# A change to a kernel

A Trainium2 kernel in raw Bass. Each change is traced through the code before it is run; then its result is given, and at the end why.

## The inputs

From the reference program:

~~~python
kernel_name = 'mk_gnn_ffn_d1_gnn_r32_0bfe18'
~~~

The reference program's inputs, by name, type and shape:

~~~text
x: float32 [3125, 256]
src: int32 [50000]
dst: int32 [50000]
edge_weight: float32 [50000]
L0_ffn_gate_w: float32 [256, 16]
L0_ffn_gate_b: float32 [16]
L0_ffn_w1: float32 [16, 256, 512]
L0_ffn_b1: float32 [16, 512]
L0_ffn_w2: float32 [16, 512, 256]
L0_ffn_b2: float32 [16, 256]
L0_ffn_gamma: float32 [256]
L0_ffn_beta: float32 [256]
~~~

## The kernel

This version passes the check below. Parts that the changes do not touch are left out, as marked.

~~~python
from contextlib import ExitStack
import concourse.bass as bass
from concourse import mybir
F32 = mybir.dt.float32
F32R = mybir.dt.float32r
BF16 = mybir.dt.bfloat16
I32 = mybir.dt.int32
U32 = mybir.dt.uint32
ALU = mybir.AluOpType
ACT = mybir.ActivationFunctionType
AX = mybir.AxisListType
P = 128
# ... lines 13 to 16 left out
        self.N, self.D, self.EDGES, self.E, self.F = n, d, e, experts, f
        self.CH = -(-n // P)
        self.FULL = n // P
        self.REST = n - self.FULL * P
        self.T = -(-e // P)
        self.TG = -(-self.T // P)
        self.LO = 160
        self.HI = self.CH * P // self.LO
        self.CW = P // self.HI
        self.W = -(-n // self.CW)
        self.M = self.CW * self.HI
# ... lines 28 to 33 left out
        self.NB = -(-steps // (self.BATCH * self.WINS)) * self.WINS
# ... lines 35 to 39 left out
        self.TB = 2 * P
        self.MT = (2 * n + experts * (self.TB - 1)) // self.TB
        self.MT += self.MT % 2
def rows_of(x, s):
    return (x[0:s.FULL * P, :].rearrange("(c p) d -> p c d", p=P), x[s.FULL * P:s.N, :])
# ... lines 45 to 53 left out
def phase_tables(nc, s, x, src, dst, ew, hf, x1, tab):
    with ExitStack() as ctx:
        def sb(name, shape, dt=F32):
            return ctx.enter_context(nc.sbuf_tensor(name, shape, dt))
        def sem(name):
            return ctx.enter_context(nc.semaphore(name))
        TG, ST, M, CW, CH, B = s.TG, s.STEPS, s.M, s.CW, s.CH, s.BATCH
# ... lines 61 to 81 left out
        rel = sb("rel", [P, ST])
# ... lines 83 to 88 stand in the diff
        std = sb("std", [P, CH])
        fix = sb("fix", [P, CH])
        rstd = sb("rstd", [P, CH])
        shift = sb("shift", [P, CH])
# ... lines 93 to 107 left out
        key_ready = sem("tab_key_ready")
        stats_ready = sem("stats_ready")
# ... lines 110 to 112 left out
        block = ctx.enter_context(nc.Block())
        head = (TG - 1) * P * P
        rows = s.EDGES // P - (TG - 1) * P
        rest = s.EDGES % P
        @block.sync
        def _(sp):
            for dram, tile in ((dst, dst_i), (src, src_i), (ew, val)):
                sp.dma_start(tile[:, 0:TG - 1, :],
                             dram[0:head].rearrange("(g p e) -> p g e", p=P, e=P)).then_inc(edges_in, 16)
            sp.wait_ge(cleared, 3)
            for dram, tile in ((dst, dst_i), (src, src_i), (ew, val)):
                sp.dma_start(tile[0:rows, TG - 1, :],
                             dram[head:head + rows * P].rearrange("(p e) -> p e", e=P)).then_inc(edges_in, 16)
                sp.dma_start(tile[rows:rows + 1, TG - 1, 0:rest],
                             dram[head + rows * P:s.EDGES].rearrange("(p e) -> p e", p=1)).then_inc(edges_in, 16)
            full, tail = rows_of(x, s)
            sp.dma_start(hf[:, 0:s.FULL, :], full).then_inc(x_in, 16)
            sp.wait_ge(cleared, 4)
            sp.dma_start(hf[0:s.REST, s.FULL, :], tail).then_inc(x_in, 16)
            sp.dma_start(x1[:, 0:s.FULL, :], full).then_inc(x1_in, 16)
            sp.wait_ge(cleared, 5)
            sp.dma_start(x1[0:s.REST, s.FULL, :], tail).then_inc(x1_in, 16)
            sp.wait_ge(x1_in, 32)
        @block.gpsimd
        def _(pool):
            g = nc.gpsimd
            kw = dict(allow_small_or_imprecise_dtypes=True)
            for t in (dst_i, src_i, val, hf, x1):
                g.memset(t[:, t.shape[1] - 1, :], 0).then_inc(cleared, 1)
# ... lines 142 to 149 stand in the diff
            for c in range(0, CH, 2):
                g.tensor_scalar(hf[:, c, :], hf[:, c, :], rstd[:, c:c + 1], shift[:, c:c + 1], ALU.mult, ALU.add)
        @block.scalar
        def _(act):
            a = nc.scalar
            def copy_expanded(q):
                for k in range(2):
                    act.wait_ge(expanded, 3 + 2 * q + k)
                    a.activation(tab.marks[:, 1 + q, k * H2:(k + 1) * H2], ps_e[:, (2 + 2 * q + k) % 6, 0:H2],
                                 ACT.Copy).then_inc(copied, 1)
            copy_expanded(0)
            copy_expanded(1)
            act.wait_ge(mv_ready, 1)
            a.activation(std[:], mv[:, :, 1], ACT.Sqrt).then_inc(std_ready, 1)
            copy_expanded(2)
            copy_expanded(3)
            act.wait_ge(rstd_ready, 2)
            act.wait_ge(x_in, 32)
            for c in range(1, CH, 2):
                a.activation(hf[:, c, :], hf[:, c, :], ACT.Identity, bias=shift[:, c:c + 1], scale=rstd[:, c:c + 1])
        @block.vector
        def _(dve):
            v = nc.vector
            count = [0]
            def link(ins):
                count[0] += 1
                ins.then_inc(link_dve, 1)
                dve.wait_ge(link_dve, count[0])
# ... lines 178 to 222 left out
            v.tensor_tensor(rstd[:], rstd[:], fix[:], ALU.mult).then_inc(rstd_ready, 1)
            dve.wait_ge(rstd_ready, 1)
            v.scalar_tensor_tensor(shift[:], mv[:, :, 0], -1.0, rstd[:], ALU.mult, ALU.mult).then_inc(rstd_ready, 1)
            by_batch = win_of[0:1, :].rearrange("p (b j) -> p b j", j=B)
# ... lines 227 to 232 stand in the diff
            link(v.tensor_tensor(slot[:].rearrange("p (b j) -> p b j", j=B), by_batch,
                                 base.unsqueeze(2).broadcast_to([1, s.NB, B]), ALU.subtract))
# ... lines 235 to 265 left out
def phase_layers(nc, s, tab, a_dram, hf, x1, moments, win, consts):
    with ExitStack() as ctx:
        def sb(name, shape, dt=F32):
            return ctx.enter_context(nc.sbuf_tensor(name, shape, dt))
        def sem(name):
            return ctx.enter_context(nc.semaphore(name))
        B, M, CW, NB, LO, WINS = s.BATCH, s.M, s.CW, s.NB, s.LO, s.WINS
        BANKS, PER = 4, s.PER_BANK
        WIDE = PER * LO
        PAIRS = B // 2
# ... lines 276 to 278 left out
        ident = sb("ident_c", [P, P])
        third_b = sb("third_b", [P, 2, B])
        none = sb("none", [P, 512], BF16)
        tabs = sem("tabs")
        third_read = sem("third_read")
        third_ready = sem("third_ready")
        key_ready = sem("key_hot_ready")
# ... lines 286 to 288 left out
        padded = sem("padded")
        const_ready = sem("const_ready")
        PARTS = [slice(p, min(p + 32, M)) for p in range(0, M, 32)]
        stored = [sem(f"stored_{n}") for n in range(len(PARTS))]
        CH, D, G, PASSES = s.CH, s.D, s.GROUP, s.PASSES
        SPR = PASSES * CH
        RING = 5
        NBANK = 8
        SHIFT = 20
# ... lines 298 to 303 stand in the diff
        halves = sb("halves", [P, G, 2, D])
        squares = sb("squares", [P, D])
# ... lines 306 to 321 left out
        scaled = sem("scaled")
        summed = sem("summed")
# ... lines 324 to 334 stand in the diff
        def steps(b):
            return slice(b * B, (b + 1) * B) if isinstance(b, int) else bass.DynSlice(b * B, B)
# ... lines 337 to 352 left out
        def users_before(w, r):
            at = w * G + r
            for back in range(1, PASSES * G + 1):
                other = (at - back) % (PASSES * G)
                if banks[other // G][other % G] == banks[w][r]:
                    return at - back + 1
        def chunks(w):
# ... lines 360 to 369 stand in the diff
                for n, part in enumerate(PARTS):
                    if late(b, 1):
# ... lines 372 to 378 stand in the diff
            def load(layer, j):
                w, k = j % SPR // CH, j % CH
                step = layer * SPR + j
                if not isinstance(step, int) or step >= RING:
                    sp.wait_ge(low_split, step - (RING - 1))
                sp.dma_start(a_raw[:, j % RING, :],
                             a_dram.rearrange("i (c n) l -> (i c) (n l)", c=s.CW)[
                                 k * P:(k + 1) * P, w * G * P:(w + 1) * G * P]).then_inc(loaded[j % RING], 16)
            for b in range(NB - len(LAST)):
                store(b, b % WINS)
                if A_AFTER <= b < A_AFTER + RING:
                    k = b - A_AFTER
                    for done in stored:
                        sp.wait_ge(done, 16 * written(k))
                    load(0, k)
            for j in range(RING, SPR + RING):
# ... lines 395 to 403 stand in the diff
            for j in range(RING, SPR):
                load(s.LAYERS - 1, j)
        @block.gpsimd
# ... lines 407 to 421 stand in the diff
            g.memset(consts.all_ones, 1.0).then_inc(const_ready, 1)
            g.memset(consts.ones_b, 1.0).then_inc(const_ready, 1)
# ... lines 424 to 431 left out
            g.iota(consts.e_part, pattern=[[0, 1]], base=0, channel_multiplier=1, **kw)
            g.iota(consts.t_row, pattern=[[1, MT]], base=0, channel_multiplier=0, **kw)
# ... lines 434 to 440 stand in the diff
                if late(b, 2):
                    act.wait_ge(multiplied, b - 1)
                    act.wait_ge(third_ready, (b - 1) * BY_ACT)
                nc.scalar.activation(third_b[:, u, :], tab.marks[:, 4, steps(b)], ACT.Copy).then_inc(third_read, 1)
                act.wait_ge(third_read, b + 1)
                act.wait_ge(key_ready, b + 1)
                for j in range(2 * DVE_PAIRS, B):
                    nc.scalar.activation(key_w[:, u, 2, j // 2, :, j % 2], key_hot[:, u, j // 2, :, j % 2], ACT.Copy,
                                         scale=third_b[:, u, j:j + 1]).then_inc(third_ready, 1)
# ... lines 450 to 458 left out
            def run(b, i):
                third(b, i % 2)
                if late(b, 1):
                    empty(b - 1, (i - 1) % WINS)
# ... lines 463 to 525 left out
        def _(dve):
            v = nc.vector
            def mark(b, k, wide):
                return tab.marks[:, k, steps(b)].rearrange("p (a q) -> p a q", q=2) \
                    .unsqueeze(2).broadcast_to([P, PAIRS, wide, 2])
            def one_hots(b, u):
# ... lines 532 to 545 stand in the diff
                one_hots(b, u)
                for k in range(3):
                    weigh(b, u, k)
# ... lines 549 to 571 left out
                def link(ins):
                    n[0] += 1
                    ins.then_inc(link_dve, 1)
                    dve.wait_ge(link_dve, layer * (LINKS * PASSES) + n[0])
# ... lines 576 to 640 left out
                slot(s.LAYERS - 1, j, True)
# ... lines 642 to 654 stand in the diff
                    max_val=s.FIELD ** 2 - 1,
# ... lines 656 to 660 left out
                places = [field(j, (BANKS - 1) * 512 + (PER - 1) * LO) for j in range(B)]
                slot = field(B, B * LO)
                pe.wait_ge(hot_ready, (b + 1) * 4)
# ... lines 664 to 675 stand in the diff
            batches(pe, multiply)
            def step(layer, w, c, u, first, last):
# ... lines 678 to 680 left out
                at = slice(c, c + 1) if isinstance(c, int) else bass.DynSlice(c, 1)
# ... lines 682 to 692 left out
            pe.wait_ge(windows_out, NB)
            with pe.Fori(0, s.LAYERS) as layer:
                for w in range(PASSES):
                    for c in range(RING):
                        step(layer, w, c, c, c == 0, False)
                    with pe.Fori(1, CH // RING - 1) as it:
                        for u in range(RING):
# ... lines 700 to 706 stand in the diff
        def sem(name):
            return ctx.enter_context(nc.semaphore(name))
        CH, D, E, MT, F4 = s.CH, s.D, s.E, s.MT, s.F // P
        NS = MT * s.TB // P
        AHEAD = 6
        K2 = 2 * CH
        KD = D // P
        ident, none, ones_b, below = consts.ident, consts.none, consts.ones_b, consts.below
        all_ones, node_id, e_row, e_part = consts.all_ones, consts.node_id, consts.e_row, consts.e_part
        t_row, spare_row, chunk_no = consts.t_row, consts.spare_row, consts.chunk_no
# ... lines 717 to 722 left out
        shift = sb("shift_y", [P, CH])
# ... lines 724 to 729 left out
        top_i = sb("top_i", [P, CH, 8], U32)
# ... lines 731 to 737 stand in the diff
        running = sb("running", [P, E, K2])
# ... lines 739 to 744 left out
        base = sb("base", [P, E])
# ... lines 746 to 754 left out
        lo_hot = sb("lo_hot_s", [P, P, K2], BF16)
        hi_hot = sb("hi_hot_s", [P, NS, K2], BF16)
        hi_no = sb("hi_no_s", [P, 2, NS, K2], BF16)
        slot_part = sb("slot_part", [P, NS])
        slot_chunk = sb("slot_chunk", [P, NS])
        slot_half = sb("slot_half", [P, NS])
        slot_row = sb("slot_row", [P, NS])
# ... lines 762 to 764 left out
        ps_c = ctx.enter_context(nc.psum_tensor("ps_c", [P, 512], F32))
# ... lines 766 to 772 stand in the diff
        shift_ready = sem("shift_ready")
# ... lines 774 to 790 left out
        block = ctx.enter_context(nc.Block())
        @block.sync
        def _(sp):
# ... lines 794 to 801 stand in the diff
                sp.wait_ge(y_odd, (n + 1) * G // 2)
# ... lines 803 to 815 stand in the diff
# ... lines 816 to 818 left out
            def copy_turned(c):
# ... lines 820 to 822 left out
                a.activation(yT[:, c % 4, :, :], ps_y[:, c % 4, 0:KD, :], ACT.Copy).then_inc(turned_even, 1)
# ... lines 824 to 839 left out
        def _(dve):
            v = nc.vector
            n_link = [0]
            def link(ins):
                n_link[0] += 1
                ins.then_inc(link_dve, 1)
                dve.wait_ge(link_dve, n_link[0])
# ... lines 847 to 890 left out
            link(v.tensor_tensor(count_f[:], running[:, :, K2 - 1], prior[:], ALU.subtract))
# ... lines 892 to 900 stand in the diff
# ... lines 901 to 915 left out
            for n, (k, cs) in enumerate(PIECES):
# ... lines 917 to 923 left out
                v.tensor_tensor(hi_no[:, 0, :, js], hi_hot[:, :, js],
                                chunk_no[:, k, cs].unsqueeze(1).broadcast_to([P, NS, C]),
                                ALU.mult).then_inc(split_ready, 1)
# ... lines 927 to 931 left out
            v.tensor_scalar(expert_hot[:], expert_f[:], e_part[:], None, ALU.is_equal).then_inc(hot_ready, 1)
# ... lines 933 to 944 stand in the diff
        def _(pe):
# ... lines 946 to 988 left out
        at = [0]
# ... lines 990 to 995 left out
        E, K2, MT = s.E, 2 * s.CH, s.MT
        NS = MT * s.TB // P
        self.all_ones = take(E * K2, F32)
        self.ident = take(P, F32)
# ... lines 1000 to 1003 left out
        self.spare_row = take(NS, F32)
        self.ones_b = take(P, BF16)
        self.below = take(P, BF16)
        self.none = take(512, BF16)
# ... lines 1008 to 1010 left out
class Routes:
# ... lines 1012 to 1034 stand in the diff
    hid = sb("hid", [P, 2, KF, TB])
    hid_high = sb("hid_high", [P, 2, KF, TB], F32R)
# ... lines 1037 to 1059 stand in the diff
    w_low_ready = [sem(f"w{n}_low_ready") for n in (1, 2)]
# ... lines 1061 to 1069 left out
    y_ready = sem("y_ready")
    def late(t, first):
        return not isinstance(t, int) or t >= first
    def one(t):
        return slice(t, t + 1) if isinstance(t, int) else bass.DynSlice(t, 1)
    def rows(t):
        return slice(t * TB, (t + 1) * TB) if isinstance(t, int) else bass.DynSlice(t * TB, TB)
    def nth(t, u):
        return (t - u) * 8 + 16
# ... lines 1079 to 1089 left out
    def there(t):
        return not isinstance(t, int) or 0 <= t < MT
    @block.sync
    def _(sp):
        def expert(t):
            return bass.DynSlice(sp.value_load(routes.expert[0:1, one(t)], min_val=0, max_val=s.E - 1), 1)
        def load(n, t, u, e):
            dram = (w1, w2)[n]
            if late(t, 2):
                sp.wait_ge(w_low_ready[n], t - 1)
            sp.dma_start(w_raw[n][:, u, :].rearrange("p (k f) -> p k f", f=dram.shape[2]),
# ... lines 1101 to 1107 stand in the diff
            if there(t):
                e = expert(t)
                load(0, t, u, e)
                load(1, t, u, e)
            if there(t - 1):
                load_b2(t - 1, 1 - u, expert(t - 1))
        for t in range(2):
            run(t, t)
        sp.dma_start(bt[:, :], beta.rearrange("(a e) -> a e", a=1).broadcast_to([P, D])).then_inc(bt_in, 16)
# ... lines 1117 to 1122 left out
    @block.gpsimd
# ... lines 1124 to 1136 stand in the diff
                    in_offset=bass.IndirectOffsetOnAxis(
                        ap=routes.token[:, t * HALVES + h:t * HALVES + h + 1], axis=0),
# ... lines 1139 to 1152 stand in the diff
            if t >= 6:
                scatter(t - 6)
            if 8 <= t < 8 + s.CH:
# ... lines 1156 to 1158 left out
                g.tensor_tensor(x1[:, c, :], x1[:, c, :], bt[:], ALU.add).then_inc(x1_ready, 1)
    @block.scalar
    def _(act):
# ... lines 1162 to 1172 left out
        def hidden(t, u):
            if late(t, 2):
                act.wait_ge(hid_ready, (t - 1) * KF)
                act.wait_ge(hid_low_ready, t - 1)
            a.activation(b1_t[:, u, :], routes.b1[:, one(t), :].rearrange("p a f -> p (a f)"),
                         ACT.Copy).then_inc(b1_ready, 1)
            act.wait_ge(b1_ready, t + 1)
            act.wait_ge(first_done, t + 1)
# ... lines 1181 to 1191 stand in the diff
                weights(1, t, u)
            if there(t + 1):
                weights(0, t + 1, 1 - u)
# ... lines 1195 to 1207 stand in the diff
        def weights(n, t, u):
            dve.wait_ge(w_high_ready[n], t + 1)
            v.tensor_tensor(w_low[n][:, u, :], w_raw[n][:, u, :], w_high[n][:, u, :].bitcast(F32),
                            ALU.subtract).then_inc(w_low_ready[n], 1)
        def tokens(t, u):
            dve.wait_ge(x_high_ready, t + 1)
            v.tensor_tensor(x_low[:, u, :, :], ps_x[:, u, :, :], x_high[:, u, :, :].bitcast(F32),
                            ALU.subtract).then_inc(x_low_ready, 1)
        def hidden(t, u):
            dve.wait_ge(hid_ready, (t + 1) * KF)
# ... lines 1218 to 1220 left out
            v.tensor_copy(hid_high[:, u, :, :], hid[:, u, :, :]).then_inc(hid_high_ready, 1)
# ... lines 1222 to 1243 stand in the diff
                weights(1, t, u)
            if there(t + 1):
                weights(0, t + 1, 1 - u)
                tokens(t + 1, 1 - u)
            if there(t):
# ... lines 1249 to 1259 stand in the diff
    @block.tensor
    def _(pe):
        mm = nc.tensor.matmul
# ... lines 1263 to 1271 left out
        def first(t, u):
# ... lines 1273 to 1276 left out
            for f in range(KF):
                n = 0
                for k in range(KD):
                    at = slice(k * F + f * P, k * F + (f + 1) * P)
# ... lines 1281 to 1285 left out
        def second(t, u):
# ... lines 1287 to 1293 stand in the diff
                for f in range(KF):
                    at = slice(f * D, (f + 1) * D)
# ... lines 1296 to 1300 left out
        def run(t, q):
            u = q % 2
            if there(t + 1):
                turn(t + 1, 1 - u, (q + 1) % QUEUE)
            if there(t):
# ... lines 1306 to 1327 stand in the diff
    rstd = sb("rstd_z", [P, CH])
# ... lines 1329 to 1335 stand in the diff
    link_dve = sem("link_z")
    shift_ready = sem("shift_z_ready")
    normalised = sem("normalised")
    scaled = sem("scaled_z")
    done = sem("rows_done")
    stored = sem("rows_stored")
    def rows(c):
# ... lines 1343 to 1368 stand in the diff
            nc.scalar.activation(std[:, r], mv[:, r, 1], ACT.Sqrt).then_inc(std_ready, 1)
            normalise(g)
    @block.vector
    def _(dve):
        v = nc.vector
        n_link = [0]
        def link(ins):
            n_link[0] += 1
            ins.then_inc(link_dve, 1)
            dve.wait_ge(link_dve, n_link[0])
# ... lines 1379 to 1381 left out
        dve.wait_ge(x1_ready, CH)
        def finish(g):
# ... lines 1384 to 1400 stand in the diff
            link(ins)
# ... lines 1402 to 1406 left out
            v.scalar_tensor_tensor(shift[:, r], mv[:, r, 0], -1.0, rstd[:, r],
                                   ALU.mult, ALU.mult).then_inc(shift_ready, 1)
# ... lines 1409 to 1411 left out
class Tables:
    def __init__(self, nc, ctx, s):
# ... lines 1414 to 1428 stand in the diff
        with ExitStack() as nodes:
            moments = nodes.enter_context(nc.sbuf_tensor("moments", [P, s.CH, 6], F32))
            win = nodes.enter_context(nc.sbuf_tensor("win", [P, s.WINS, (s.BATCH + 1) * s.LO], F32))
            consts = RouteConstants(s, win)
            with ExitStack() as stairs:
                tab = Tables(nc, stairs, s)
# ... lines 1435 to 1445 stand in the diff
    import numpy as np
# ... lines 1447 to 1458 left out
~~~

## The check

Each version is built for the chip and then run in the instruction-level simulator with its race detector on. The run must end, and the outputs must be finite and agree with the reference within bounds. A version can fail by a data race, a semaphore race, a deadlock, NaN or inf, wrong values, a read of memory that it has not written, or a refusal by the build. The simulator fills memory that was never written with NaN and refuses most reads of bytes that still belong to an earlier tile.

## Change 1, to the kernel above

~~~diff
--- before.py
+++ after.py
@@ -83,6 +83,7 @@
         slot = sb("slot", [1, ST])
         bank = sb("bank", [1, ST])
         moved = sb("moved", [1, s.NB])
+        fresh = sb("fresh", [1, s.NB])
         fields = sb("fields", [1, s.NB, 2 * s.ROW])
         stats = sb("stats", [P, CH, 6])
         mv = sb("mv", [P, CH, 2])
@@ -142,8 +143,7 @@
             g.iota(tile_id[:], pattern=[[P, TG]], base=0, channel_multiplier=1, **kw).then_inc(iotas, 1)
             g.iota(step_id[:], pattern=[[1, ST]], base=0, channel_multiplier=0, **kw).then_inc(iotas, 1)
             g.memset(ones[:], 1.0).then_inc(iotas, 1)
-            g.iota(tab.key_tab[:, 0:M, :], pattern=[[1, M], [0, 2]], base=0, channel_multiplier=0, **kw)
-            g.memset(tab.key_tab[:, M:P, :], -2.0)
+            g.iota(tab.key_tab[:], pattern=[[1, M], [0, 2]], base=0, channel_multiplier=0, **kw)
             g.iota(tab.lo_tab[:], pattern=[[1, s.LO], [0, 2]], base=0, channel_multiplier=0, **kw)
             pool.wait_ge(rstd_ready, 2)
             pool.wait_ge(x_in, 32)
@@ -227,6 +227,9 @@
             base = by_batch[:, :, 0]
             v.memset(moved[:, 0:1], 0.0)
             link(v.tensor_tensor(moved[:, 1:s.NB], base[:, 1:s.NB], base[:, 0:s.NB - 1], ALU.subtract))
+            link(v.memset(fresh[:, 0:1], 0.0))
+            link(v.tensor_tensor(fresh[:, 1:s.NB], base[:, 1:s.NB], by_batch[:, 0:s.NB - 1, B - 1], ALU.subtract))
+            link(v.scalar_tensor_tensor(moved[:], fresh[:], float(B), moved[:], ALU.mult, ALU.add))
             link(v.memset(fields[:], 0.0))
             v.tensor_scalar(fields[:, :, B], moved[:], float(B), float(s.LO), ALU.min, ALU.mult)
             v.tensor_scalar(tab.base[:], base, float(s.W - 1), None, ALU.min)
@@ -298,6 +301,8 @@
         X_FROM = 8
         A_AFTER = NB - 12
         LAST = {6: NB - 2, 10: NB - 1}
+        PAD_AT = 14
+        PADDING = -(-(CH * P) // CW) - s.W
         a_raw = sb("a_raw", [P, RING, G * P])
         a_high = sb("a_high", [P, RING, G * P], F32R)
         a_low = sb("a_low", [P, RING, G * P], F32R)
@@ -324,11 +329,10 @@
         LINKS = 5
         with ExitStack() as early:
             lo_hot, key_hot, key_w = [early.enter_context(nc.sbuf_tensor(name, shape, BF16)) for name, shape in (
-                ("lo_hot", [P, 2, PAIRS, LO, 2]), ("key_hot", [P, 2, PAIRS, P, 2]), ("key_w", [P, 2, 3, PAIRS, P, 2]))]
+                ("lo_hot", [P, 2, PAIRS, LO, 2]), ("key_hot", [P, 2, PAIRS, M, 2]), ("key_w", [P, 2, 3, PAIRS, M, 2]))]
             ps_w = early.enter_context(nc.psum_tensor("ps_w", [P, 2, BANKS * 512], F32))
         h_both = sb("h_both", [P, CH, 2, D], F32R)
         ps = ctx.enter_context(nc.psum_tensor("ps_rows", [P, NBANK, 2 * D], F32))
-        zeros = a_raw[:].rearrange("p u c -> p (u c)")
         block = ctx.enter_context(nc.Block())
         def late(b, first):
             return not isinstance(b, int) or b >= first
@@ -360,10 +364,6 @@
             return range(w * G, (w + 1) * G)
         @block.sync
         def _(sp):
-            first = s.W * CW
-            sp.wait_ge(tabs, 3)
-            sp.dma_start(a_dram.rearrange("i (c n) l -> (i c) (n l)", c=CW)[first:s.CH * P, :],
-                         zeros[0:s.CH * P - first, :]).then_inc(padded, 16)
             def store(b, i):
                 base = sp.value_load(tab.base[0:1, one(b)], min_val=0, max_val=s.W - 1)
                 sp.wait_ge(windows_out, b + 1)
@@ -372,7 +372,12 @@
                         sp.wait_ge(stored[n], b * 16)
                     sp.dma_start(a_dram[bass.DynSlice(base, B), part, :].rearrange("i p l -> p i l"),
                                  win[part, i, 0:B * LO].rearrange("p (i l) -> p i l", l=LO)).then_inc(stored[n], 16)
-            sp.wait_ge(padded, 16)
+            def pad():
+                for done in stored:
+                    sp.wait_ge(done, 16 * NB)
+                sp.dma_start(a_dram[s.W:s.W + PADDING, :, :].rearrange("i p l -> p i l"),
+                             win[0:M, 0, B * LO:(B + 1) * LO].unsqueeze(1).broadcast_to(
+                                 [M, PADDING, LO])).then_inc(padded, 16)
             def written(k):
                 last = min((k + 1) * P - 1, s.N - 1) // CW
                 return min((s.T - 1 + last) // B + 1, NB)
@@ -395,9 +400,13 @@
                 if j < CH:
                     for done in stored:
                         sp.wait_ge(done, 16 * written(j))
+                if j == CH - 1:
+                    sp.wait_ge(padded, 16)
                 load(0, j)
                 if j in LAST:
                     store(LAST[j], LAST[j] % WINS)
+                if j == PAD_AT:
+                    pad()
             with sp.Fori(1, s.LAYERS - 1) as layer:
                 for j in range(RING, SPR + RING):
                     load(layer, j)
@@ -407,15 +416,13 @@
         def _(pool):
             g = nc.gpsimd
             g.memset(none[:], 0.0).then_inc(tabs, 1)
-            g.memset(zeros[:], 0.0).then_inc(tabs, 1)
             g.memset(win[:, :, B * LO:(B + 1) * LO], 0.0).then_inc(tabs, 1)
             g.memset(ones[:], 1.0).then_inc(tabs, 1)
-            pool.wait_ge(tabs, 4)
+            pool.wait_ge(tabs, 3)
             g.affine_select(out=ident[:], in_=ones[:], pattern=[[1, P]], compare_op=ALU.is_equal,
                             fill=0.0, base=0, channel_multiplier=-1).then_inc(tabs, 1)
             kw = dict(allow_small_or_imprecise_dtypes=True)
-            for done in stored:
-                pool.wait_ge(done, 16 * NB)
+            pool.wait_ge(padded, 16)
             pool.wait_ge(multiplied, NB)
             E, MT, K2 = s.E, s.MT, 2 * s.CH
             NS = MT * s.TB // P
@@ -434,7 +441,7 @@
             g.iota(consts.lo_tab, pattern=[[1, P], [0, K2]], base=0, channel_multiplier=0, **kw)
             g.iota(consts.hi_tab, pattern=[[1, NS], [0, K2]], base=0, channel_multiplier=0, **kw)
             g.iota(consts.chunk_no, pattern=[[CH, 2], [1, CH]], base=1, channel_multiplier=0, **kw)
-            g.iota(consts.spare_row, pattern=[[P, NS]], base=CH * P, channel_multiplier=1, **kw)
+            g.iota(consts.spare_row, pattern=[[P, NS]], base=(2 * CH + 1) * P, channel_multiplier=1, **kw)
         @block.scalar
         def _(act):
             def third(b, u):
@@ -532,14 +539,14 @@
                 if late(b, 2):
                     dve.wait_ge(multiplied, b - 1)
                     dve.wait_ge(third_ready, (b - 1) * BY_ACT)
-                v.tensor_tensor(key_hot[:, u, :, :, :], tab.key_tab[:].unsqueeze(1).broadcast_to([P, PAIRS, P, 2]),
-                                mark(b, 0, P), ALU.is_equal).then_inc(key_ready, 1)
+                v.tensor_tensor(key_hot[:, u, :, :, :], tab.key_tab[:].unsqueeze(1).broadcast_to([P, PAIRS, M, 2]),
+                                mark(b, 0, M), ALU.is_equal).then_inc(key_ready, 1)
                 v.tensor_tensor(lo_hot[:, u, :, :, :], tab.lo_tab[:].unsqueeze(1).broadcast_to([P, PAIRS, LO, 2]),
                                 mark(b, 1, LO), ALU.is_equal).then_inc(hot_ready, 1)
             def weigh(b, u, k):
                 n = DVE_PAIRS if k == 2 else PAIRS
                 dve.wait_ge(key_ready, b + 1)
-                v.tensor_tensor(key_w[:, u, k, 0:n, :, :], key_hot[:, u, 0:n, :, :], mark(b, 2 + k, P)[:, 0:n, :, :],
+                v.tensor_tensor(key_w[:, u, k, 0:n, :, :], key_hot[:, u, 0:n, :, :], mark(b, 2 + k, M)[:, 0:n, :, :],
                                 ALU.mult).then_inc(hot_ready, 1)
             def run(b, i):
                 u = i % 2
@@ -642,13 +649,14 @@
         @block.tensor
         def _(pe):
             mm = nc.tensor.matmul
-            pe.wait_ge(tabs, 5)
+            pe.wait_ge(tabs, 4)
             def multiply(b, i):
                 u = i % 2
                 if late(b, 2):
                     pe.wait_ge(windows_out, b - 1)
+                wide = 16 if late(b, 2) else 512
                 for bank in range(BANKS):
-                    mm(ps_w[:, u, bank * 512:(bank + 1) * 512], none[:, 0:P], none[:, :],
+                    mm(ps_w[:, u, bank * 512:bank * 512 + wide], none[:, 0:P], none[:, 0:wide],
                        start=True, stop=False, skip_group_check=True)
                 words = nc.values_load_multi_w_load_instructions(
                     tab.place[0:1, one(b), :].rearrange("p b w -> p (b w)"), engines=[mybir.EngineType.PE], min_val=0,
@@ -664,12 +672,12 @@
                 pe.wait_ge(third_ready, (b + 1) * BY_ACT)
                 for j in range(B):
                     for k in range(3):
-                        ins = mm(ps_w[:, u, bass.DynSlice(places[j], LO)], key_w[:, u, k, j // 2, :, j % 2],
+                        ins = mm(ps_w[0:M, u, bass.DynSlice(places[j], LO)], key_w[:, u, k, j // 2, :, j % 2],
                                  lo_hot[:, u, j // 2, :, j % 2],
                                  start=False, stop=False, skip_group_check=True)
                 if late(b, 1):
                     pe.wait_ge(windows_out, b)
-                    ins = mm(ps_w[:, u, bass.DynSlice(places[0], LO)], ident[:, :],
+                    ins = mm(ps_w[0:M, u, bass.DynSlice(places[0], LO)], ident[:, 0:M],
                              win[:, (i - 1) % WINS, bass.DynSlice(slot, LO)],
                              start=False, stop=False, skip_group_check=True)
                 ins.then_inc(multiplied, 1)
@@ -700,7 +708,7 @@
                             step(layer, w, it * RING + u, u, False, False)
                     for u in range(RING):
                         step(layer, w, CH - RING + u, u, False, u == RING - 1)
-def phase_route(nc, s, consts, moments, x1, y, gate_w, gate_b, b1, routes, y_dram, z_dram):
+def phase_route(nc, s, consts, moments, x1, y, gate_w, gate_b, b1, routes, y_dram):
     with ExitStack() as ctx:
         def sb(name, shape, dt=F32):
             return ctx.enter_context(nc.sbuf_tensor(name, shape, dt))
@@ -731,7 +739,6 @@
         gap = sb("gap", [P, CH])
         ex = sb("ex", [P, CH])
         den = sb("den", [P, CH])
-        shares = sb("shares", [P, CH, 2])
         choice = sb("choice", [P, 2, CH])
         absent = sb("absent", [P, CH])
         chosen = sb("chosen", [P, E, K2])
@@ -766,7 +773,6 @@
         ps_b = ctx.enter_context(nc.psum_tensor("ps_b", [P, 512], F32))
         consts_in = sem("consts_in")
         link_dve = sem("link_y")
-        shares_ready = sem("shares_ready")
         y_stored = sem("y_stored")
         mv_ready = sem("mv_y_ready")
         std_ready = sem("std_y_ready")
@@ -794,8 +800,7 @@
             sp.dma_start(gw[:, :, :], gate_w.rearrange("(k p) e -> p k e", p=P)).then_inc(consts_in, 16)
             sp.dma_start(gb[:, :], gate_b.rearrange("(a e) -> a e", a=1).broadcast_to([P, E])).then_inc(consts_in, 16)
             sp.dma_start(b1_sb[:, :], b1).then_inc(consts_in, 16)
-            full, tail = rows_of(y_dram[:, 0:D], s)
-            z_full, z_tail = rows_of(z_dram[0:s.N, :], s)
+            full, tail = rows_of(y_dram, s)
             G = s.FULL // 4
             for n in range(4):
                 sp.wait_ge(y_even, -(-(n + 1) * G // 2))
@@ -803,13 +808,7 @@
                 sp.dma_start(full[:, n * G:(n + 1) * G, :], y[:, n * G:(n + 1) * G, :]).then_inc(y_stored, 16)
             sp.wait_ge(y_even, (CH + 1) // 2)
             sp.dma_start(tail, y[0:s.REST, s.FULL, :]).then_inc(y_stored, 16)
-            sp.dma_start(z_full, y[:, 0:s.FULL, :]).then_inc(y_stored, 16)
-            sp.dma_start(z_tail, y[0:s.REST, s.FULL, :]).then_inc(y_stored, 16)
-            full, tail = rows_of(y_dram[:, D:D + 2], s)
-            sp.wait_ge(shares_ready, 2)
-            sp.dma_start(full, shares[:, 0:s.FULL, :]).then_inc(y_stored, 16)
-            sp.dma_start(tail, shares[0:s.REST, s.FULL, :]).then_inc(y_stored, 16)
-            sp.wait_ge(y_stored, 16 * 9)
+            sp.wait_ge(y_stored, 16 * 5)
         @block.scalar
         def _(act):
             a = nc.scalar
@@ -892,9 +891,8 @@
             v.tensor_copy(count_b[:], count_f[:]).then_inc(counts, 1)
             dve.wait_ge(exp_ready, 1)
             link(v.tensor_scalar(den[:], ex[:], 1.0, None, ALU.add))
-            v.reciprocal(shares[:, :, 0], den[:]).then_inc(shares_ready, 1)
-            dve.wait_ge(shares_ready, 1)
-            v.tensor_tensor(shares[:, :, 1], ex[:], shares[:, :, 0], ALU.mult).then_inc(shares_ready, 1)
+            link(v.reciprocal(routes.weight[:, 0, :], den[:]))
+            link(v.tensor_tensor(routes.weight[:, 1, :], ex[:], routes.weight[:, 0, :], ALU.mult))
             dve.wait_ge(counted, 1)
             link(v.tensor_scalar(n_tiles[:], ps_c[:, 0:E], 1.0 / s.TB, (s.TB - 1) / 2.0 / s.TB, ALU.mult, ALU.add))
             link(v.tensor_scalar(n_tiles[:], n_tiles[:], MAGIC, None, ALU.add))
@@ -933,12 +931,11 @@
             dve.wait_ge(slots_ready, 1)
             link(v.tensor_copy(slot_part[:], ps_s[:, NS:2 * NS]))
             link(v.tensor_scalar(slot_chunk[:], ps_s[:, 0:NS], 1.0, None, ALU.subtract))
-            link(v.tensor_scalar(routes.pick[:, :, 1], slot_chunk[:], CH - 0.5, None, ALU.is_gt))
-            v.tensor_scalar(routes.pick[:, :, 0], slot_chunk[:], CH - 0.5, None, ALU.is_lt)
-            link(v.scalar_tensor_tensor(slot_half[:], routes.pick[:, :, 1], -float(CH), slot_chunk[:], ALU.mult, ALU.add))
+            link(v.scalar_tensor_tensor(slot_row[:], slot_chunk[:], float(P), slot_part[:], ALU.mult, ALU.add))
+            link(v.tensor_scalar(slot_half[:], slot_chunk[:], CH - 0.5, -float(CH), ALU.is_gt, ALU.mult))
+            link(v.tensor_tensor(slot_half[:], slot_half[:], slot_chunk[:], ALU.add))
             link(v.tensor_scalar(slot_half[:], slot_half[:], 0.0, None, ALU.max))
-            link(v.scalar_tensor_tensor(slot_row[:], slot_half[:], float(P), slot_part[:], ALU.mult, ALU.add))
-            v.tensor_copy(routes.token[:], slot_row[:])
+            v.scalar_tensor_tensor(routes.token[:], slot_half[:], float(P), slot_part[:], ALU.mult, ALU.add)
             link(v.scalar_tensor_tensor(spare_row[:], slot_chunk[:], -0.5, spare_row[:], ALU.is_lt, ALU.mult))
             v.tensor_tensor(routes.row[:], slot_row[:], spare_row[:], ALU.add)
         @block.tensor
@@ -1012,23 +1009,26 @@
     def __init__(self, nc, ctx, s):
         def sb(name, shape, dt=F32):
             return ctx.enter_context(nc.sbuf_tensor(name, shape, dt))
-        self.pick = sb("r_pick", [P, s.MT * s.TB // P, 2])
+        self.weight = sb("r_weight", [P, 2, s.CH])
         self.token = sb("r_token", [P, s.MT * s.TB // P], U32)
         self.row = sb("r_row", [P, s.MT * s.TB // P], U32)
         self.expert = sb("r_expert", [P, s.MT], I32)
         self.b1 = sb("r_b1", [P, s.MT, s.F // P])
-def phase_experts(nc, s, ctx, block, routes, x1, w1, w2, b2, beta, y_dram, z_dram):
+def phase_experts(nc, s, ctx, early, block, routes, x1, w1, w2, b2, beta, y_dram, moe_dram):
     def sb(name, shape, dt=F32):
-        return ctx.enter_context(nc.sbuf_tensor(name, shape, dt))
+        return early.enter_context(nc.sbuf_tensor(name, shape, dt))
     def sem(name):
         return ctx.enter_context(nc.semaphore(name))
     D, F, MT, TB = s.D, s.F, s.MT, s.TB
     KD, KF, HALVES = D // P, F // P, TB // P
     WN = KD * F
+    ident = ctx.enter_context(nc.sbuf_tensor("ident_e", [P, P], F32))
+    none = ctx.enter_context(nc.sbuf_tensor("none_e", [P, 512], BF16))
+    diag = ctx.enter_context(nc.sbuf_tensor("diag", [P, 2, s.CH, P], F32))
     w_high = [sb(f"w{n}_high", [P, 2, WN], F32R) for n in (1, 2)]
     w_low = [sb(f"w{n}_low", [P, 2, WN], F32R) for n in (1, 2)]
     b2_t = sb("b2_t", [P, 2, D])
-    x_t = sb("x_t", [P, 4, HALVES, D + 2])
+    x_t = sb("x_t", [P, 4, HALVES, D])
     x_high = sb("x_high", [P, 2, KD, TB], F32R)
     x_low = sb("x_low", [P, 2, KD, TB], F32R)
     b1_t = sb("b1_t", [P, 2, KF])
@@ -1037,23 +1037,17 @@
     hid_low = sb("hid_low", [P, 2, KF, TB], F32R)
     y_t = sb("y_t", [P, 2, HALVES, D])
     ones = sb("ones_e", [P, P])
-    ident = sb("ident_e", [P, P])
     w_raw = [sb(f"w{n}_raw", [P, 2, WN]) for n in (1, 2)]
     bt = sb("bt", [P, D])
-    share = sb("share", [P, 4, HALVES, 2])
-    w_t = sb("w_t", [P, 4, HALVES])
     QUEUE = 4
-    ps_x = ctx.enter_context(nc.psum_tensor("ps_x", [P, 2, KD, TB], F32))
-    ps_h = ctx.enter_context(nc.psum_tensor("ps_h", [P, 2, KF, TB], F32))
-    ps_o = ctx.enter_context(nc.psum_tensor("ps_o", [P, 2, HALVES, D], F32))
+    ps_x = early.enter_context(nc.psum_tensor("ps_x", [P, 2, KD, TB], F32))
+    ps_h = early.enter_context(nc.psum_tensor("ps_h", [P, 2, KF, TB], F32))
+    ps_o = early.enter_context(nc.psum_tensor("ps_o", [P, 2, HALVES, D], F32))
     x_loaded = [sem(f"tokens_in_{q}") for q in range(QUEUE)]
-    z_added = sem("results_added")
+    y_stored = [sem(f"results_out_{u}") for u in range(2)]
     w_loaded = [[sem(f"w{n}_in_{u}") for u in range(2)] for n in (1, 2)]
     bt_in = sem("beta_in")
-    share_ready = sem("share_ready")
-    share_added = sem("share_added")
     x1_ready = sem("x1_ready")
-    biased = sem("biased")
     b2_loaded = [sem(f"b2_in_{u}") for u in range(2)]
     tabs = sem("ident_ready")
     w_high_ready = [sem(f"w{n}_high_ready") for n in (1, 2)]
@@ -1101,7 +1095,7 @@
                          dram[e, :, :].rearrange("a (k p) f -> p (a k) f", p=P)).then_inc(w_loaded[n][u], 16)
         def load_b2(t, u, e):
             if late(t, 2):
-                sp.wait_ge(biased, (t - 1) * HALVES)
+                sp.wait_ge(y_ready, (t - 1) * HALVES)
             sp.dma_start(b2_t[:, u, :], b2[e, :].broadcast_to([P, D])).then_inc(b2_loaded[u], 16)
         def run(t, q):
             u = q % 2
@@ -1124,13 +1118,13 @@
     def _(pool):
         g = nc.gpsimd
         g.memset(ones[:], 1.0).then_inc(tabs, 1)
-        pool.wait_ge(tabs, 1)
+        g.memset(none[:], 0.0).then_inc(tabs, 1)
+        pool.wait_ge(tabs, 2)
         g.affine_select(out=ident[:], in_=ones[:], pattern=[[1, P]], compare_op=ALU.is_equal,
                         fill=0.0, base=0, channel_multiplier=-1).then_inc(tabs, 1)
         def gather(t):
             if t >= QUEUE:
                 pool.wait_ge(x_turned, t - QUEUE + 1)
-                pool.wait_ge(share_added, t - QUEUE + 1)
             for h in range(HALVES):
                 g.indirect_dma_start(
                     out=x_t[:, t % QUEUE, h, :], out_offset=None, in_=y_dram,
@@ -1139,14 +1133,12 @@
                 ).then_inc(x_loaded[t % QUEUE], 16)
         def scatter(t):
             pool.wait_ge(y_ready, (t + 1) * HALVES)
-            if t:
-                pool.wait_ge(z_added, 16 * HALVES * t)
             for h in range(HALVES):
                 g.indirect_dma_start(
-                    out=z_dram, out_offset=bass.IndirectOffsetOnAxis(
+                    out=moe_dram, out_offset=bass.IndirectOffsetOnAxis(
                         ap=routes.row[:, t * HALVES + h:t * HALVES + h + 1], axis=0),
-                    in_=y_t[:, t % 2, h, :], in_offset=None, compute_op=ALU.add,
-                ).then_inc(z_added, 16)
+                    in_=y_t[:, t % 2, h, :], in_offset=None,
+                ).then_inc(y_stored[t % 2], 16)
         for t in range(MT + 6):
             if t < MT:
                 gather(t)
@@ -1181,11 +1173,6 @@
             for f in range(KF):
                 a.activation(hid[:, u, f, :], ps_h[:, u, f, :], ACT.Relu,
                              bias=b1_t[:, u, f:f + 1]).then_inc(hid_ready, 1)
-        def weigh(t, u, q):
-            for h in range(HALVES):
-                act.wait_ge(biased, t * HALVES + (h + 1))
-                a.activation(y_t[:, u, h, :], y_t[:, u, h, :], ACT.Copy,
-                             scale=w_t[:, q, h:h + 1]).then_inc(y_ready, 1)
         def run(t, q):
             u = q % 2
             if there(t):
@@ -1195,13 +1182,10 @@
                 tokens(t + 1, 1 - u)
             if there(t):
                 hidden(t, u)
-            if there(t - 1):
-                weigh(t - 1, 1 - u, (q + 3) % QUEUE)
         weights(0, 0, 0)
         tokens(0, 0)
         iterations(act, MT - 2, run)
-        for t in (MT - 1, MT):
-            run(t, t % QUEUE)
+        run(MT - 1, (MT - 1) % QUEUE)
     @block.vector
     def _(dve):
         v = nc.vector
@@ -1222,22 +1206,13 @@
             dve.wait_ge(hid_high_ready, t + 1)
             v.tensor_tensor(hid_low[:, u, :, :], hid[:, u, :, :], hid_high[:, u, :, :].bitcast(F32),
                             ALU.subtract).then_inc(hid_low_ready, 1)
-        def shares(t, q):
-            if late(t, QUEUE):
-                dve.wait_ge(y_ready, (t - QUEUE + 1) * HALVES)
-            at = slice(t * HALVES, (t + 1) * HALVES) if isinstance(t, int) else bass.DynSlice(t * HALVES, HALVES)
-            v.tensor_tensor(share[:, q, :, :], x_t[:, q, :, D:D + 2], routes.pick[:, at, :],
-                            ALU.mult).then_inc(share_ready, 1)
-            dve.wait_ge(share_ready, t + 1)
-            v.tensor_tensor(w_t[:, q, :], share[:, q, :, 0], share[:, q, :, 1], ALU.add).then_inc(share_added, 1)
         def result(t, u):
             dve.wait_ge(b2_loaded[u], nth(t, u))
             dve.wait_ge(second_done, t + 1)
-            dve.wait_ge(share_added, t + 1)
             if late(t, 2):
-                dve.wait_ge(z_added, (t - 1) * (16 * HALVES))
+                dve.wait_ge(y_stored[u], (nth(t, u) - 16) * HALVES)
             for h in range(HALVES):
-                v.tensor_tensor(y_t[:, u, h, :], ps_o[:, u, h, :], b2_t[:, u, :], ALU.add).then_inc(biased, 1)
+                v.tensor_tensor(y_t[:, u, h, :], ps_o[:, u, h, :], b2_t[:, u, :], ALU.add).then_inc(y_ready, 1)
         def run(t, q):
             u = q % 2
             if there(t):
@@ -1249,11 +1224,8 @@
                 hidden(t, u)
             if there(t - 1):
                 result(t - 1, 1 - u)
-            if there(t + 1):
-                shares(t + 1, (q + 1) % QUEUE)
         weights(0, 0, 0)
         tokens(0, 0)
-        shares(0, 0)
         iterations(dve, MT - 2, run)
         for t in (MT - 1, MT):
             run(t, t % QUEUE)
@@ -1287,7 +1259,7 @@
             pe.wait_ge(hid_low_ready, t + 1)
             pe.wait_ge(w_low_ready[1], t + 1)
             if late(t, 2):
-                pe.wait_ge(biased, (t - 1) * HALVES)
+                pe.wait_ge(y_ready, (t - 1) * HALVES)
             for half in range(HALVES):
                 n = 0
                 tokens = slice(half * P, (half + 1) * P)
@@ -1306,22 +1278,26 @@
                 first(t, u)
             if there(t - 1):
                 second(t - 1, 1 - u)
-        pe.wait_ge(tabs, 2)
+        pe.wait_ge(tabs, 3)
         turn(0, 0, 0)
         iterations(pe, MT - 2, run)
         for t in (MT - 1, MT):
             run(t, t % QUEUE)
-    return x1_ready, z_added
-def phase_combine(nc, s, ctx, block, x1, z, gamma, z_dram, out, x1_ready, z_added):
+    return x1_ready, tabs, ident, none, diag, y_ready, y_stored
+def phase_combine(nc, s, ctx, block, routes, x1, y, gamma, moe_dram, out, x1_ready, tabs, ident, none, diag, y_ready,
+                  y_stored):
     def sb(name, shape, dt=F32):
         return ctx.enter_context(nc.sbuf_tensor(name, shape, dt))
     def sem(name):
         return ctx.enter_context(nc.semaphore(name))
     CH, D = s.CH, s.D
-    cuts = [0, 3, 8, 15, 21, CH]
+    cuts = [0, 2, 6, 11, 16, 21, CH]
     GROUPS = [range(a, b) for a, b in zip(cuts, cuts[1:])]
     NG = len(GROUPS)
+    found = sb("found", [P, CH, 2, D])
     gm = sb("gm", [P, D])
+    NBANK = 8
+    ps_z = ctx.enter_context(nc.psum_tensor("ps_z", [P, NBANK, 512], F32))
     stats = sb("stats_z", [P, CH, 6])
     mv = sb("mv_z", [P, CH, 2])
     std = sb("std_z", [P, CH])
@@ -1329,7 +1305,9 @@
     fix = sb("fix_z", [P, CH])
     shift = sb("shift_z", [P, CH])
     gm_in = sem("gm_in")
-    z_in = [sem(f"z_in_{g}") for g in range(NG)]
+    found_in = [[sem(f"found_{g}_{k}") for k in range(2)] for g in range(NG)]
+    diag_ready = sem("diag_ready")
+    mixed = sem("mixed")
     stats_ready = sem("stats_z_ready")
     mv_ready = sem("mv_z_ready")
     std_ready = sem("std_z_ready")
@@ -1343,26 +1321,53 @@
         return P if c < s.FULL else s.REST
     @block.sync
     def _(sp):
-        full, tail = rows_of(z_dram[0:s.N, :], s)
+        def load(dram, tile, into, g):
+            full, tail = rows_of(dram, s)
+            cs = slice(GROUPS[g].start, min(GROUPS[g].stop, s.FULL))
+            sp.dma_start(tile[:, cs, :], full[:, cs, :]).then_inc(into, 16)
+            if g == NG - 1:
+                sp.dma_start(tile[0:s.REST, s.FULL, :], tail).then_inc(into, 16)
         sp.dma_start(gm[:, :], gamma.rearrange("(a e) -> a e", a=1).broadcast_to([P, D])).then_inc(gm_in, 16)
-        sp.wait_ge(z_added, s.MT * 16 * (s.TB // P))
+        for done_u in y_stored:
+            sp.wait_ge(done_u, s.MT // 2 * 16 * (s.TB // P))
         for g in range(NG):
-            cs = slice(GROUPS[g].start, min(GROUPS[g].stop, s.FULL))
-            sp.dma_start(z[:, cs, :], full[:, cs, :]).then_inc(z_in[g], 16)
-            if g == NG - 1:
-                sp.dma_start(z[0:s.REST, s.FULL, :], tail).then_inc(z_in[g], 16)
+            for k in range(2):
+                load(moe_dram[k * CH * P:k * CH * P + s.N, :], found[:, :, k, :], found_in[g][k], g)
         for c in range(CH):
             sp.wait_ge(done, c + 1)
-            sp.dma_start(out[c * P:c * P + rows(c), :], z[0:rows(c), c, :]).then_inc(stored, 16)
+            sp.dma_start(out[c * P:c * P + rows(c), :], y[0:rows(c), c, :]).then_inc(stored, 16)
         sp.wait_ge(stored, 16 * CH)
+    @block.tensor
+    def _(pe):
+        pe.wait_ge(y_ready, s.MT * (s.TB // P))
+        for _ in range(36):
+            nc.tensor.matmul(ps_z[:, NBANK - 1, :], none[:, 0:P], none[:, :], start=True, stop=True)
+        for g in range(NG):
+            for k in range(2):
+                pe.wait_ge(found_in[g][k], 16 + 16 * (g == NG - 1))
+            for c in GROUPS[g]:
+                n = rows(c)
+                pe.wait_ge(diag_ready, 2 * (c + 1))
+                if c >= NBANK:
+                    pe.wait_ge(normalised, c - NBANK + 1)
+                nc.tensor.matmul(ps_z[0:n, c % NBANK, 0:D], ident[0:n, 0:n], y[0:n, c, :], start=True, stop=False)
+                nc.tensor.matmul(ps_z[0:n, c % NBANK, 0:D], diag[0:n, 0, c, 0:n], found[0:n, c, 0, :],
+                                 start=False, stop=False)
+                nc.tensor.matmul(ps_z[0:n, c % NBANK, 0:D], diag[0:n, 1, c, 0:n], found[0:n, c, 1, :],
+                                 start=False, stop=True).then_inc(mixed, 1)
     @block.scalar
     def _(act):
         def normalise(g):
             act.wait_ge(shift_ready, g + 1)
             for c in GROUPS[g]:
                 n = rows(c)
-                nc.scalar.activation(z[0:n, c, :], z[0:n, c, :], ACT.Identity, bias=shift[0:n, c:c + 1],
+                nc.scalar.activation(y[0:n, c, :], ps_z[0:n, c % NBANK, 0:D], ACT.Identity, bias=shift[0:n, c:c + 1],
                                      scale=rstd[0:n, c:c + 1]).then_inc(normalised, 1)
+        act.wait_ge(tabs, 3)
+        for c in range(CH):
+            for k in range(2):
+                nc.scalar.activation(diag[:, k, c, :], ident[:, :], ACT.Copy,
+                                     scale=routes.weight[:, k, c:c + 1]).then_inc(diag_ready, 1)
         for g in range(NG):
             act.wait_ge(mv_ready, g + 2)
             r = slice(GROUPS[g].start, GROUPS[g].stop)
@@ -1384,17 +1389,17 @@
             for c in GROUPS[g]:
                 n = rows(c)
                 dve.wait_ge(normalised, c + 1)
-                v.tensor_tensor(z[0:n, c, :], z[0:n, c, :], gm[0:n, :], ALU.mult).then_inc(scaled, 1)
+                v.tensor_tensor(y[0:n, c, :], y[0:n, c, :], gm[0:n, :], ALU.mult).then_inc(scaled, 1)
             for c in GROUPS[g]:
                 n = rows(c)
                 dve.wait_ge(scaled, c + 1)
-                v.tensor_tensor(z[0:n, c, :], z[0:n, c, :], x1[0:n, c, :], ALU.add).then_inc(done, 1)
+                v.tensor_tensor(y[0:n, c, :], y[0:n, c, :], x1[0:n, c, :], ALU.add).then_inc(done, 1)
         for g in range(NG):
             cs = GROUPS[g]
             r = slice(cs.start, cs.stop)
-            dve.wait_ge(z_in[g], 16 + 16 * (g == NG - 1))
             for c in cs:
-                v.bn_stats(stats[0:rows(c), c, :], z[0:rows(c), c, :]).then_inc(stats_ready, 1)
+                dve.wait_ge(mixed, c + 1)
+                v.bn_stats(stats[0:rows(c), c, :], ps_z[0:rows(c), c % NBANK, 0:D]).then_inc(stats_ready, 1)
             for c in cs:
                 dve.wait_ge(stats_ready, c + 1)
                 ins = v.bn_aggr(mv[0:rows(c), c, :], stats[0:rows(c), c, :])
@@ -1414,15 +1419,15 @@
         def sb(name, shape, dt=F32):
             return ctx.enter_context(nc.sbuf_tensor(name, shape, dt))
         self.lo_tab = sb("lo_tab", [P, s.LO, 2], BF16)
-        self.key_tab = sb("key_tab", [P, P, 2], BF16)
+        self.key_tab = sb("key_tab", [P, s.M, 2], BF16)
         self.marks = sb("tab_marks", [P, 5, s.STEPS], BF16)
         self.place = sb("tab_place", [1, s.NB, s.ROW], I32)
         self.base = sb("tab_base", [1, s.NB], I32)
 def program(nc, x, src, dst, edge_weight, gate_w, gate_b, w1, b1, w2, b2, gamma, beta, out):
     s = Sizes(x.shape[0], x.shape[1], src.shape[0], gate_w.shape[1], w1.shape[2])
     a_dram = nc.dram_tensor("a_rows", [s.WALL, s.M, s.LO], F32, kind="Internal").ap()
-    y_dram = nc.dram_tensor("tokens", [s.N, s.D + 2], F32, kind="Internal").ap()
-    z_dram = nc.dram_tensor("sums", [s.CH * P + s.MT * s.TB, s.D], F32, kind="Internal").ap()
+    y_dram = nc.dram_tensor("tokens", [s.N, s.D], F32, kind="Internal").ap()
+    moe_dram = nc.dram_tensor("results", [2 * s.CH * P + s.MT * s.TB, s.D], F32, kind="Internal").ap()
     with ExitStack() as ctx:
         routes = Routes(nc, ctx, s)
         x1, hf = [ctx.enter_context(nc.sbuf_tensor(name, [P, s.CH, s.D], F32)) for name in ("x1", "hf")]
@@ -1435,11 +1440,11 @@
                 phase_tables(nc, s, x, src, dst, edge_weight, hf, x1, tab)
                 phase_layers(nc, s, tab, a_dram, hf, x1, moments, win, consts)
             y = hf
-            phase_route(nc, s, consts, moments, x1, y, gate_w, gate_b, b1, routes, y_dram, z_dram)
-        z = hf
+            phase_route(nc, s, consts, moments, x1, y, gate_w, gate_b, b1, routes, y_dram)
         with ExitStack() as tail, nc.Block() as block:
-            x1_ready, z_added = phase_experts(nc, s, tail, block, routes, x1, w1, w2, b2, beta, y_dram, z_dram)
-            phase_combine(nc, s, tail, block, x1, z, gamma, z_dram, out, x1_ready, z_added)
+            with ExitStack() as early:
+                shared = phase_experts(nc, s, tail, early, block, routes, x1, w1, w2, b2, beta, y_dram, moe_dram)
+            phase_combine(nc, s, tail, block, routes, x1, y, gamma, moe_dram, out, *shared)
 NAMES = ["x", "src", "dst", "edge_weight", "L0_ffn_gate_w", "L0_ffn_gate_b", "L0_ffn_w1", "L0_ffn_b1",
          "L0_ffn_w2", "L0_ffn_b2", "L0_ffn_gamma", "L0_ffn_beta"]
 def kernel(**inputs):
~~~

### Trace

**Step 1. Hunks in order.**
- phase_tables: new `fresh` [1, NB]. `key_tab` narrows to M, one iota. `moved` gains `B * fresh`.
- phase_layers: `PAD_AT`, `PADDING`, `key_hot`/`key_w` at M wide. The `zeros` view is gone and `pad()` moves behind the stores. `tabs` counts drop by one. gpsimd waits on `padded`. `spare_row` base becomes (2CH+1)*P.
- PE in phase_layers: zeroing matmuls 16 wide from b = 2. Products go to `ps_w[0:M]`.
- phase_route: `shares` is replaced by `routes.weight`, five `y_stored` DMAs, new `slot_row`/`token`/`row` arithmetic.
- phase_experts: most SBUF and all PSUM move to a stack `early`; `ident`, `none`, `diag` go to `ctx`. Weighting is removed, the scatter is plain into `moe_dram`, with semaphores `y_stored[u]`.
- phase_combine: `found`, `gm`, `ps_z`, statistics, a PE mix through `diag`, output through `y`.
- program: `early` closes before phase_combine allocates, inside one Block.

**Step 2. Sizes.** `ps_rows` [P, 8, 2*D] at one bank per entry gives D = 256, KD = 2. `cuts` ends at CH, RING = 5 divides CH, and the layout fits CH = 25, FULL = 24. HI = 3200//160 = 20, CW = 6, M = 120. PSUM of the experts: ps_x 1024 words, ps_o 1024, ps_h 2*KF*256. KF = 4 fills the 4096 words exactly.

**Step 3. Key tables.** Can a reader see columns 120 to 127? `key_hot`, `key_w` and `mark(b, 0, M)` are all M wide, and the output is `ps_w[0:M]`. `ident[:, 0:M]` gives M outputs. Shapes agree.

**Step 4. Narrow zeroing.** For b >= 2 a 16-column `start=True` matmul clears bits over the whole 2 KiB bank on the quadrants written (the Trainium skill's PSUM page), so the first product in any column past those 16 overwrites, and in those 16 it adds onto the zeros just written. Columns past those 16 that no step touches keep old finite data. Does the carry read such a slot? With base' equal to the last window of the previous batch, `fresh` = 0 and slot `moved` was touched. With base' one higher, `fresh` = 1, `moved` >= B, and `ALU.min` with B picks the zero slot at B*LO. Stale rows above the last window go to `a_dram` and are overwritten by later batches or, behind the last batch, by `pad()`. How padding steps set `win_of` is left out. No fault is shown.

**Step 5. pad().** LAST stores occur at j = 6 and 10, and pad at j = 14 waits for all `stored` at 16*NB. Chunk 24 (rows 3072 to 3199) is the only one holding rows from W*CW on; `if j == CH - 1: sp.wait_ge(padded, 16)` stands before its load. The source slot is memset behind `tabs`, which PE waits on before any window leaves. Rows up to 534 existed for the old rearranged view too. `tabs`: none, win, ones = 3, affine = 4; PE waits 4. gpsimd overwrites `win` only after `padded`, which covers the stores as well.

**Step 6. Routing.** For an empty slot, chunk = -1 and row = -128 + 6528 + p + 128j, so 6400 upward, below 6400 + MT*256. A real slot uses chunk 0 to 49, rows below 6400. Destinations are distinct, as a plain scatter needs. `slot_half`: chunk 30 gives -25 + 30 = 5; -1 is clamped to 0. Each dependent operation is behind a `link`. `y_stored` is 4 + 1 DMAs, and the wait is 16*5.

**Step 7. Result buffers.** Tile t = 2, u = 0: `(nth - 16)*2` = 32, exactly tile 0's two scatters. Tile 3, u = 1: also 32. At the end each parity reaches MT/2*32, as the combine waits. `b2_t` and `ps_o` reuse now wait on `y_ready`, incremented by the very add that reads both.

**Step 8. PSUM reuse.** `ps_z` takes all eight banks over ps_x, ps_h, ps_o. PE waits `y_ready` at MT*2, behind the last DVE reads of ps_o; reads of ps_h and ps_x precede those through `hid_ready` and `x_low_ready`. From c = 8, PE waits `normalised` c - 7, and groups of at most five leave room in eight banks, so no cycle appears.

**Step 9. SBUF reuse.** From the start of `early`: w_high 2*8192 = 16384, w_low to 32768, b2_t 2048 to 34816, x_t 8192 to 43008, x_high 4096 to 47104, x_low 4096 to 51200, b1_t 32 to 51232, then hid 8192 to 59424. In phase_combine, after the stack closes, `found` = 25*2*256*4 = 51200 bytes takes [0, 51200), and `gm` takes [51200, 52224). Thus `gm` lies on all of `b1_t` and on the first 992 bytes of `hid`. If KF were 2, `gm` would fall on the end of `y_t`, on `ones` and on the start of `w_raw` instead, still inside `early`.

Who orders the first writes? `found` loads stand behind `for done_u in y_stored: sp.wait_ge(...)`, which means every expert result has left. The `gm` load stands before those waits: `sp.dma_start(gm[:, :], gamma...)`, then `for done_u in y_stored`.

**Step 10. What sync has waited for by then.** The last printed expert action on sync is `load_b2(MT - 1, ...)`, with `y_ready >= (MT - 2)*HALVES`: tiles 0 to MT-3 are finished. On DVE, `hidden(MT-2)` precedes `result(MT-3)`, so hid's u = 0 half was already read. Tile MT-1 is not covered. ACT's `hidden(MT-1)` writes `b1_t[:, 1, :]` and reads it as the bias of four Relu activations, after `first_done` MT. Nothing links that with the gamma DMA, and no later wait on sync is printed before it. The DMA may land before the copy, between copy and Relu (gamma as bias), or after. Conversely a late `b1_t` write would spoil gamma. This is two unordered accesses to the same bytes. Lines 1117 to 1122 are left out, but the printed calls need that space for the loop and last trips.

**Step 11. The rest.** The statistics tiles sit behind `gm`, also on `hid`, but DVE writes them only after `mixed`, hence after all results. `bt` lies near byte 96800, beyond combine's tiles. `diag` and `ident` are in `ctx`, apart from the reuse; ACT waits `tabs` 3. `y` is read by PE before `mixed`, and ACT writes it after.

**Step 12. Weighing.** The routing, padding and scatter counts close. What stays open is the gamma load into memory freed by `early` while the last tile still uses `b1_t`. It holds on every schedule as an unordered pair, so a race detector should be met first. The doubt is in the allocator's placement and the unseen sync lines. The forecast is a data race.

Verdict before the run: it fails with a data race (chance of passing: 20 in 100).

### Result

The version read memory that it had not written, or went out of bounds.

~~~text
RuntimeError: Attempt to read data for sbuf tensor b1_t (id: 122) accessed memory that's potentially conflicting with
  - gm (line 1290, 
~~~

## Trying a fix

Steps 9 and 10 found this: the read of `b1_t` that the simulator refuses meets bytes already taken by `gm`; line 1290 is inside `phase_combine`'s `sb`, and the message is cut there. The repair tried here issues the gamma load behind both `y_stored` waits, like `found`.

~~~diff
--- before.py
+++ after.py
@@ -1328,7 +1328,7 @@
             if g == NG - 1:
                 sp.dma_start(tile[0:s.REST, s.FULL, :], tail).then_inc(into, 16)
-        sp.dma_start(gm[:, :], gamma.rearrange("(a e) -> a e", a=1).broadcast_to([P, D])).then_inc(gm_in, 16)
         for done_u in y_stored:
             sp.wait_ge(done_u, s.MT // 2 * 16 * (s.TB // P))
+        sp.dma_start(gm[:, :], gamma.rearrange("(a e) -> a e", a=1).broadcast_to([P, D])).then_inc(gm_in, 16)
         for g in range(NG):
             for k in range(2):
~~~

The final scatters follow `y_ready`, which follows `second_done` and, through `hid_ready`, the last reads of `b1_t`; gamma can then take the bytes. No count or size changes. A wait on `gm_in` closes no cycle where it follows the last expert result on its engine, though that line is left out. What remains is a second fault behind the first, likely among the statistics tiles on `hid` or in the PSUM reuse; both seem ordered in the printed code. Chance of passing: 83 in 100.

The patched version passed the check.

The run confirms that the gamma load's early position caused the failure, and no second fault shows in the check; the patched version was not run on a chip. The patch cures it: the shared bytes stay, but `gm` is written only after every expert result has left. It gives up the overlap of the gamma load with the last expert tiles. Where `gm_in` is waited on is left out, so the printed code does not show whether the forecast's condition there holds; the passing run met no deadlock.

## Why change 1 failed

The check's text gives the nearest rule: the simulator "refuses most reads of bytes that still belong to an earlier tile". The message shows such a refusal for two tensors that share bytes, with the read made through the older one, `b1_t`, and the later `gm` named as the conflict. Before the change, `phase_experts` and `phase_combine` allocated from one stack that stayed open, so their tensors never overlapped and the early gamma load was safe.

A chip would likely be harmed (not run): gamma could serve as the Relu bias, or a later `b1_t` copy could spoil gamma. The Trainium skill's architecture page says that the engines run in parallel and that unsynchronised access to the same memory is a real hazard.

The trace in hindsight. Steps 9 and 10 reached the right pair, the right lines and the right order, and the patched version passing bears them out. The false step is 12: "an unordered pair, so a race detector should be met first". It assumed which checker speaks first, although the check's text gives a separate rule on who owns the bytes. The lack of order holds on every schedule; a refused read depends also on the timing of the run, in which the gamma load had likely taken the bytes before that read of `b1_t`.

Step 10 was right to single out tile MT-1. The wait at (MT - 2)*HALVES leaves tile MT-2's result open too, but its `b1_t` reads are over by then, since DVE's `hidden(MT-2)` waits for `hid_ready` at (MT - 1)*KF and precedes `result(MT-3)`.

Step 11 is wrong that DVE writes all the statistics tiles: ACT writes `std`, behind `mv_ready`, and so likely also after the results; the line that gives `mv_ready` its extra count is left out, and if that line writes `mv`, step 11's claim of writes only after `mixed` fails for it too. The trace named no second fault, and the passing run met none.

To carry over. When buffers are released inside a block and the space is allocated again, check for each new tensor that its first write stands behind the last use of the bytes it covers. If an old-name read can follow a new-name write, expect that this simulator may report ownership of the bytes before a race.
